# A change to a kernel

A Trainium2 kernel in raw Bass. Each change is traced through the code before it is run; then its result is given, and at the end why.

## The inputs

The reference program's inputs, by name, type and shape:

~~~text
x: float32 [625, 512]
src: int32 [10000]
dst: int32 [10000]
L0_gnn_W1: float32 [512, 512]
L0_gnn_b1: float32 [512]
L0_gnn_W2: float32 [512, 512]
L0_gnn_b2: float32 [512]
L0_ffn_gate_w: float32 [8, 512]
L0_ffn_gate_b: float32 [8]
L0_ffn_w1: float32 [8, 512, 2048]
L0_ffn_b1: float32 [8, 2048]
L0_ffn_w2: float32 [8, 2048, 512]
L0_ffn_b2: float32 [8, 512]
L1_gnn_W1: float32 [512, 512]
L1_gnn_b1: float32 [512]
L1_gnn_W2: float32 [512, 512]
L1_gnn_b2: float32 [512]
L1_ffn_gamma_norm: float32 [512]
L1_ffn_Wq_w: float32 [512, 16384]
L1_ffn_Wq_b: float32 [16384]
L1_ffn_Wkv_w: float32 [512, 2048]
L1_ffn_Wkv_b: float32 [2048]
L1_ffn_aw1_w: float32 [1024, 100]
L1_ffn_aw1_b: float32 [100]
L1_ffn_aw2_w: float32 [100, 100]
L1_ffn_aw2_b: float32 [100]
L1_ffn_wz_g1: float32 [16384]
L1_ffn_wz_w1: float32 [16384, 1024]
L1_ffn_wz_b1: float32 [1024]
L1_ffn_wz_g2: float32 [1024]
L1_ffn_wz_w2: float32 [1024, 512]
L1_ffn_wz_b2: float32 [512]
~~~

## The kernel

This version passes the check below. Parts that the changes do not touch are left out, as marked.

~~~python
import concourse.bass as bass
from concourse import mybir
from contextlib import ExitStack
STOP = None
class Queues:
    def __init__(self):
        self.items = {e: [] for e in ("pe", "v", "a", "g", "sp")}
        self.count = {e: 0 for e in self.items}
        self.signalled = {e: set() for e in self.items}
    def op(self, eng, fn, *waits):
        for w in flat(waits):
            self.items[eng].append(("wait", w))
            if w[0] != "dma":
                self.signalled[w[0]].add(w[1])
        n = self.count[eng]
        self.count[eng] += 1
        self.items[eng].append(("op", fn, n))
        return (eng, n)
    def last(self, eng):
        return (eng, self.count[eng] - 1) if self.count[eng] else None
    def play(self, eng, q, sems):
        value = {e: {n: k + 1 for k, n in enumerate(sorted(s))} for e, s in self.signalled.items()}
# ... lines 23 to 26 left out
                sem, val, key = (w[1], w[2], w[3]) if w[0] == "dma" else (sems[w[0]], value[w[0]][w[1]], w[0])
# ... lines 28 to 34 left out
def flat(ws):
    out = []
    for w in ws:
        if w is None:
            continue
        if isinstance(w, list):
            out += flat(w)
        else:
            out.append(w)
    return out
class Chain:
    def __init__(self, Q, *start):
        self.Q, self.last = Q, list(start)
    def do(self, eng, fn, *waits):
        self.last = [self.Q.op(eng, fn, self.last, *waits)]
        return self.last[0]
    def v(self, fn, *w):
        return self.do("v", fn, *w)
    def a(self, fn, *w):
        return self.do("a", fn, *w)
    def g(self, fn, *w):
        return self.do("g", fn, *w)
    def pe(self, fn, *w):
        return self.do("pe", fn, *w)
def program(nc, I, out):
    f32, f32r, f16, i32 = mybir.dt.float32, mybir.dt.float32r, mybir.dt.float16, mybir.dt.int32
    ALU, ACT, AX = mybir.AluOpType, mybir.ActivationFunctionType, mybir.AxisListType
    Q = Queues()
    T5, P, D, NP = 5, 125, 512, 628
    HALF = NP // 2
    MAXN, EPS = 1.0 - 0.004, 1e-15
    NE, CAP, CS = 8, 93, 94
    BASE = 16512
    ctx = ExitStack()
    with ctx:
        def sem(name):
            return ctx.enter_context(nc.semaphore(name))
        place = {}
        def at(name, shape, dt, off):
            size = 4 if dt in (f32, f32r, i32) else 2
            n = size
            for k in shape[1:]:
                n *= k
            place[name] = off + (n + 31) // 32 * 32
            assert BASE + off + n <= nc.sbuf_usable_end, (name, off, n)
            return nc.alloc_sbuf_tensor_at(name, shape, dt, offset=BASE + off)
        def after(name):
            return place[name]
        PS = ctx.enter_context(nc.psum_tensor("PS", [128, 8, 512], f32))
        esem = {e: sem(f"e_{e}") for e in ("pe", "v", "a", "g")}
        X = at("X", [P, T5, D], f32, 0)
        ident = at("ident", [128, 128], f32, after("X"))
        ones = at("ones", [128, 128], f32, after("ident"))
        SM = at("SM", [128, 512], f32, after("ones"))
# ... lines 89 to 91 left out
        miT = at("miT", [128, 20], f32, after("b1T"))
        hp = at("hp", [128, 8], f32, after("miT"))
        hm = at("hm", [128, 8], f32, after("hp"))
        CTO = after("hm")
        CT = at("CT", [P, T5, NP], f32, CTO)
        RAWO = after("CT")
        RAW = [at(f"RAW{k}", [128, 4, 512], f32, RAWO + 8192 * k) for k in range(8)]
        SCR = RAWO + 8 * 8192
        cols = [0]
        def sm(n):
            c = cols[0]
            cols[0] += n
            assert cols[0] <= 512
            return SM[0:P, c:c + n]
# ... lines 106 to 117 left out
        NFIRST = len(srcs)
# ... lines 119 to 135 left out
        def slot_of(n):
            return n % 8 if n < NFIRST else (n - NFIRST) % 4
# ... lines 138 to 150 left out
        def chunk(n):
            return RAW[slot_of(n)], loaded[n]
        def release(n, *toks):
            slot_free[slot_of(n)] = flat(toks)
            fill()
        ndma = [0]
        def dma(dst, src, *waits, name=None):
            s = sem(f"s_d{ndma[0]}")
            ndma[0] += 1
            Q.op("sp", lambda q: q.dma_start(dst, src).then_inc(s, 16), *waits)
            return ("dma", s, 16, f"d{ndma[0]}")
        def row(name):
            return I[name].rearrange("(a n) -> a n", a=1)
        def barrier():
            toks = [Q.last(e) for e in ("pe", "v", "a", "g")]
            for e in ("pe", "v", "a", "g"):
                for w in flat(toks):
                    if w[0] != e or e != "pe":
                        Q.items[e].append(("wait", w))
                        Q.signalled[w[0]].add(w[1])
            return flat(toks)
        bank = [[] for _ in range(8)]
        def V(fn, *w):
            return Q.op("v", fn, *w)
        def A(fn, *w):
            return Q.op("a", fn, *w)
        def G(fn, *w):
            return Q.op("g", fn, *w)
        def mm(o, l, r, start, stop, *w, skip=False):
            if skip:
                return Q.op("pe", lambda q: q.matmul(o, l, r, start=start, stop=stop, skip_group_check=True), *w)
            return Q.op("pe", lambda q: q.matmul(o, l, r, start=start, stop=stop), *w)
        def tr(o, i, idn, *w):
            return Q.op("pe", lambda q: q.transpose(o, i, idn), *w)
        def tt(o, a, b, op):
            return lambda q: q.tensor_tensor(out=o, in0=a, in1=b, op=op)
        def ts(o, a, s1, s2, op0, op1=None):
            if op1 is None:
                return lambda q: q.tensor_scalar(o, a, s1, None, op0)
            return lambda q: q.tensor_scalar(o, a, s1, s2, op0, op1)
        def stt(o, a, s, b, op0, op1, acc=None):
            if acc is None:
                return lambda q: q.scalar_tensor_tensor(out=o, in0=a, scalar=s, in1=b, op0=op0, op1=op1)
            return lambda q: q.scalar_tensor_tensor(out=o, in0=a, scalar=s, in1=b, op0=op0, op1=op1, accum_out=acc)
        def act(o, i, f, bias=None, scale=None, acc=None):
            kw = {}
            if bias is not None:
                kw["bias"] = bias
            if scale is not None:
                kw["scale"] = scale
            if acc is not None:
                kw["accum_out"] = acc
            return lambda q: q.activation(o, i, f, **kw)
        def cp(o, i):
            return lambda q: q.tensor_copy(o, i)
        def rcp(o, i):
            return lambda q: q.reciprocal(o, i)
        def power(o, i, e):
            return lambda q: q.tensor_tensor(out=o, in0=i, in1=e, op=ALU.pow)
        A0 = SCR
        U = at("U", [P, T5, D], f32, A0)
        UT = at("UT", [128, 4, NP], f32, after("U"))
        WT1 = at("WT1", [128, 4, 512], f32, after("UT"))
        WT2 = at("WT2", [128, 4, 512], f32, after("WT1"))
        M = at("M", [P, T5, D], f32, after("WT2"))
        TT = at("TT", [P, T5, D], f32, after("M"))
        SQ = at("SQ", [128, 4, NP], f32, after("TT"))
        Y1 = at("Y1", [P, D], f32, after("SQ"))
        Y2 = at("Y2", [P, D], f32, after("Y1"))
        JA = at("JA", [128, NP], f32, after("Y2"))
        JV = at("JV", [128, NP], f32, after("JA"))
        NOH = 6
        OH = at("OH", [P, NOH, 2, 626], f16, after("JV"))
# ... lines 224 to 249 left out
        def sqrt_(c, o, i):
            n = i.shape[1]
            c.g(power(o, i, hp[0:i.shape[0], 0:n]), t_const)
        def layernorm(c, U):
            st = sm(30)
            mv = sm(10)
            rs = sm(5)
            for t in range(T5):
                c.v(lambda q, t=t: q.bn_stats(st[:, 6 * t:6 * t + 6], X[:, t, :]))
            for t in range(T5):
                c.v(lambda q, t=t: q.bn_aggr(mv[:, 2 * t:2 * t + 2], st[:, 6 * t:6 * t + 6]))
            c.v(ts(rs, mv[:, 1:10:2], 1e-5, None, ALU.add))
            c.g(power(rs, rs, hm[0:P, 0:5]), t_const)
            for t in range(T5):
                c.v(ts(U[:, t, :], X[:, t, :], mv[:, 2 * t:2 * t + 1], rs[:, t:t + 1], ALU.subtract, ALU.mult))
        def transpose_tokens(src, dst_evac, *w):
            toks = []
            for f in range(4):
                b0, b1 = 2 * f, 2 * f + 1
                for t in range(T5):
                    o = PS[:, b0, P * t:P * t + P] if t < 4 else PS[:, b1, 0:P]
                    tk = tr(o, src[:, t, 128 * f:128 * f + 128], ident[0:P, 0:P], t_id, bank[b0], bank[b1], *w)
                r = dst_evac(f, PS[:, b0, 0:500], PS[:, b1, 0:P], tk)
                bank[b0] = bank[b1] = flat([r])
                toks.append(r)
            return flat(toks)
        def evac_plain(dst):
            def go(f, pa, pb, tk):
                if f % 2:
                    return [A(act(dst[:, f, 0:500], pa, ACT.Copy), tk), A(act(dst[:, f, 500:625], pb, ACT.Copy), tk)]
                return [V(cp(dst[:, f, 0:500], pa), tk), V(cp(dst[:, f, 500:625], pb), tk)]
            return go
# ... lines 282 to 315 left out
        def bias_point(c, Y, d):
            ss, y2, y21 = sm(1), sm(1), sm(1)
            c.a(act(JA[0:P, 0:D], Y[:, :], ACT.Square, acc=ss), d)
            cc, _ = expmap_scale(c, ss, None)
            c.v(ts(Y[:, :], Y[:, :], cc, None, ALU.mult))
            c.a(act(JA[0:P, 0:D], Y[:, :], ACT.Square, acc=y2))
            c.v(ts(y21, y2, 1.0, None, ALU.add))
            return y2, y21
# ... lines 324 to 383 left out
        ch = Chain(Q)
        ch.last = [d_x]
# ... lines 386 to 391 left out
        def weight_T(n, WT, b0):
            W, d = chunk(n)
            toks = []
            for i in range(4):
                b = b0 + i
                for o in range(4):
                    tk = tr(PS[:, b, 128 * o:128 * o + 128], W[:, o, 128 * i:128 * i + 128], ident[:, :], t_id, d, bank[b])
                ev = V(cp(WT[:, i, :], PS[:, b, :]), tk) if i % 2 else A(act(WT[:, i, :], PS[:, b, :], ACT.Copy), tk)
                bank[b] = [ev]
                toks.append(ev)
            release(n, tk)
            return toks
        t_w1 = weight_T(0, WT1, 0)
        t_w2 = weight_T(1, WT2, 4)
        def token_matmul(src, W, b_of, *w):
            out_ = []
            for t in range(T5):
                b = b_of(t)
                for k in range(4):
                    tk = mm(PS[0:P, b, :], src[:, k, P * t:P * t + P], W[:, k, :], k == 0, k == 3, bank[b], *w)
                out_.append(tk)
            return out_
# ... lines 414 to 422 left out
        bank[7] = [t_vec]
# ... lines 424 to 426 left out
        S = sm(5)
# ... lines 428 to 459 left out
        bank[7] = list(ch.last)
        ch.g(power(dis, dis, hm[0:P, 0:5]))
        def scaled(c, S):
            c.v(tt(S, S, dis, ALU.mult))
            for t in range(T5):
                c.v(ts(TT[:, t, :], M[:, t, :], S[:, t:t + 1], None, ALU.mult))
            return list(c.last)
        def aggregate_T(src, *w):
            out_ = []
            for f in range(4):
                for h in range(2):
                    b = 2 * f + h
                    for k in range(T5):
                        tk = mm(PS[:, b, 0:HALF], src[:, k, 128 * f:128 * f + 128], CT[:, k, HALF * h:HALF * h + HALF],
                                k == 0, k == 4, bank[b], *w)
                out_.append(tk)
            return out_
        def pair(f):
            return PS[:, 2 * f:2 * f + 2, 0:HALF]
        def halves(ap):
            return ap.rearrange("p (h n) -> p h n", h=2)
        t_T = scaled(ch, S)
        ag = aggregate_T(TT, t_T, t_ct)
        t_sq = []
# ... lines 484 to 500 left out
        bank[7] = list(ch.last)
# ... lines 502 to 517 left out
        def finish():
            s = sem("s_out")
            Q.op("sp", lambda q: q.dma_start(out.rearrange("(t p) d -> p t d", p=P), X[:, :, :]).then_inc(s, 16), ch.last)
            Q.items["sp"].append(("wait", ("dma", s, 16, "out")))
            for k in range(8):
                Q.items["sp"].append(("wait", ("dma", s_raw[k], slot_count[k], f"raw{k}")))
        def moe():
            bt = barrier()
            cols[0] = 0
            U = at("mU", [P, T5, D], f32, SCR)
            XFH = at("XFH", [P, T5, D], f32r, after("mU"))
            XFL = at("XFL", [P, T5, D], f32r, after("XFH"))
            UT = at("mUT", [128, 4, NP], f32, after("XFL"))
# ... lines 531 to 533 left out
            LG = at("LG", [P, T5, 8], f32, after("gb"))
            WM = at("WM", [P, T5, 8], f32, after("LG"))
            WSP = at("WSP", [P, T5, 8, 2], f32r, after("WM"))
            c4 = at("c4", [P, 2, T5, 64], f32, after("WSP"))
            LT8 = at("LT8", [P, 64], f32, after("c4"))
            WMT = at("WMT", [8, 625], f32, after("LT8"))
            SEL = at("SEL", [8, 8, P], f32, after("WMT"))
            BIGM = at("BIGM", [P, 625], f32, after("SEL"))
            io94 = at("io94", [P, CS], f32, after("BIGM"))
            WB = at("WB", [P, 625], f32, after("io94"))
            JU = at("JU", [P, 625], f32, after("WB"))
            PO = at("PO", [P, T5, CS], f32r, after("JU"))
            PT = at("PT", [CS, 2, 625], f32r, after("PO"))
            XG = at("XG", [128, 2, 4 * CS], f32, after("PT"))
            GE = at("GE", [128, 16, CS], f32, after("XG"))
            B2 = at("B2", [CS, 2, D], f32, after("GE"))
            OT = at("OT", [CS, D], f32, after("B2"))
            OS = at("OS", [CS, 2, D], f32r, after("OT"))
            OSL = at("OSL", [CS, 2, D], f32r, after("OS"))
# ... lines 553 to 582 left out
            def b8(ap):
                return ap.unsqueeze(2).broadcast_to([P, T5, 8])
# ... lines 585 to 605 left out
            ch.v(tt(WM[:, :, :], LG[:, :, :], r8, ALU.add))
            ch.v(cp(WSP[:, :, :, 0], LG[:, :, :]))
            ch.v(tt(WSP[:, :, :, 1], LG[:, :, :], WSP[:, :, :, 0].bitcast(f32), ALU.subtract))
            t_wsp = list(ch.last)
            for t in range(T5):
                o = PS[0:8, 4, P * t:P * t + P] if t < 4 else PS[0:8, 5, 0:P]
                tk = tr(o, WM[:, t, :], ident[0:P, 0:P], ch.last, bank[4], bank[5])
            ch.v(cp(WMT[:, 0:500], PS[0:8, 4, 0:500]), tk)
            t_wmt = [ch.v(cp(WMT[:, 500:625], PS[0:8, 5, 0:P]))]
            bank[4] = bank[5] = t_wmt
            st = {"po": [], "pt": [[], []], "xg": [[], []], "wb": [], "rank": None, "b2": [[], []], "os": [[], []]}
            rk = [SM[0:P, 100 + 10 * k:110 + 10 * k] for k in range(2)]
            sw = [SM[0:CS, 130 + 4 * k:134 + 4 * k] for k in range(2)]
            def rank(e):
                k = e % 2
                for (b, lo, hi) in ((4, 0, 512), (5, 512, 625)):
                    tk = mm(PS[0:P, b, 0:hi - lo], SEL[:, e, :], WMT[:, lo:hi], True, True, t_wmt, t_c, bank[b])
                e1 = A(act(WB[:, 0:512], PS[0:P, 4, :], ACT.Copy), tk, st["wb"])
                e2 = A(act(WB[:, 512:625], PS[0:P, 5, 0:113], ACT.Copy), tk)
                bank[4], bank[5] = [e1], [e2]
                c = Chain(Q)
                for t in range(T5):
                    n = P * (t + 1)
                    c.v(lambda q, t=t: q.tensor_scalar(JU[:, :], WB[:, :], WM[:, t, e:e + 1], None, ALU.is_gt, ALU.add, accum_out=rk[k][:, t:t + 1]), e1, e2)
                    c.v(stt(JU[:, 0:n], WB[:, 0:n], WM[:, t, e:e + 1], BIGM[:, 500 - P * t:625], ALU.is_equal, ALU.mult, acc=rk[k][:, 5 + t:6 + t]))
                st["wb"] = list(c.last)
                c.v(tt(rk[k][:, 0:5], rk[k][:, 0:5], rk[k][:, 5:10], ALU.add))
                for t in range(T5):
                    c.v(ts(PO[:, t, :], io94[:, :], rk[k][:, t:t + 1], None, ALU.is_equal), st["po"] if t == 0 else None)
                st["rank"] = list(c.last)
            def dispatch(e):
                k = e % 2
                for t in range(T5):
                    o = PS[0:CS, 4, P * t:P * t + P] if t < 4 else PS[0:CS, 5, 0:P]
                    tk = tr(o, PO[:, t, :].bitcast(f32), ident[0:P, 0:P], st["rank"], bank[4], bank[5])
                e1 = A(act(PT[:, k, 0:500], PS[0:CS, 4, 0:500], ACT.Copy), tk, st["pt"][k])
                e2 = A(act(PT[:, k, 500:625], PS[0:CS, 5, 0:P], ACT.Copy), tk)
                bank[4], bank[5] = [e1], [e2]
                for t in range(T5):
                    tk = mm(PS[0:CS, 7, 0:2], PO[:, t, :], WSP[:, t, e, :], t == 0, t == 4, t_wsp, bank[7])
                a1 = V(cp(sw[k][:, 0:2], PS[0:CS, 7, 0:2]), tk)
                a2 = V(tt(sw[k][:, 2:3], sw[k][:, 0:1], sw[k][:, 1:2], ALU.add), a1)
                bank[7] = [a1]
                for f in range(4):
                    for t in range(T5):
                        for i, xf in enumerate((XFH, XFL)):
                            tk = mm(PS[:, 6, CS * f:CS * f + CS], xf[:, t, 128 * f:128 * f + 128], PO[:, t, :],
                                    t == 0 and i == 0, t == 4 and i == 1, t_xf, bank[6])
                e3 = V(cp(XG[:, k, :], PS[:, 6, 0:4 * CS]), tk, st["xg"][k])
                bank[6] = [e3]
                st["po"] = [tk]
                return {"xg": [e3], "pt": [e1, e2], "sw": [a2]}
            def load_b2(e):
                return dma(B2[:, e % 2, :], I["L0_ffn_b2"][e:e + 1, :].broadcast_to([CS, D]), bt, st["b2"][e % 2])
            n0 = 2
            rank(0)
# ... lines 662 to 664 left out
            for e in range(NE):
                k = e % 2
                t_ge = []
                for c in range(4):
                    W, d = chunk(n0 + 8 * e + c)
                    b = c % 2
                    for j in range(4):
                        for kk in range(4):
                            tk = mm(PS[:, b, CS * j:CS * j + CS], W[:, kk, 128 * j:128 * j + 128], XG[:, k, CS * kk:CS * kk + CS],
                                    kk == 0, kk == 3, d, now["xg"], bank[b])
                    release(n0 + 8 * e + c, tk)
                    for j in range(4):
                        jj = 4 * c + j
                        g = A(act(GE[:, jj, :], PS[:, b, CS * j:CS * j + CS], ACT.Gelu, bias=b1T[:, 16 * e + jj:16 * e + jj + 1]), tk, ge_free, t_vec)
                    bank[b] = [g]
                    t_ge.append(g)
                st["xg"][k] = [tk]
                if e + 1 < NE:
                    rank(e + 1)
                    d_b2n = load_b2(e + 1)
                for c in range(4):
                    W, d = chunk(n0 + 8 * e + 4 + c)
                    for kk in range(4):
                        tk = mm(PS[0:CS, 2, :], GE[:, 4 * c + kk, :], W[:, kk, :], c == 0 and kk == 0, c == 3 and kk == 3, d, t_ge[c], bank[2])
                    release(n0 + 8 * e + 4 + c, tk)
                ge_free = [tk]
                o1 = V(tt(OT[:, :], PS[0:CS, 2, :], B2[:, k, :], ALU.add), tk, d_b2)
                bank[2] = [o1]
                st["b2"][k] = [o1]
                o2 = V(ts(OT[:, :], OT[:, :], sw[k][:, 2:3], None, ALU.mult), o1, now["sw"])
                o3 = V(cp(OS[:, k, :], OT[:, :]), o2, st["os"][k])
                o4 = V(tt(OSL[:, k, :], OT[:, :], OS[:, k, :].bitcast(f32), ALU.subtract), o3)
                this = now
                if e + 1 < NE:
                    now = dispatch(e + 1)
                    d_b2 = d_b2n
                for t in range(T5):
                    b = 3 if t % 2 else 2
                    mm(PS[0:P, b, :], PT[:, k, P * t:P * t + P], OS[:, k, :], True, False, o3, this["pt"], bank[b])
                    tk = mm(PS[0:P, b, :], PT[:, k, P * t:P * t + P], OSL[:, k, :], False, True, o4)
                    xo = V(tt(X[:, t, :], X[:, t, :], PS[0:P, b, :], ALU.add), tk)
                    bank[b] = [xo]
                st["os"][k] = st["pt"][k] = [tk]
            ch.last = [xo]
        def gnn1():
            bt = barrier()
            cols[0] = 0
            U = at("gU", [P, T5, D], f32, SCR)
            TT = at("gT", [P, T5, D], f32, after("gU"))
            UT = at("gUT", [128, 4, NP], f32, after("gT"))
            BB = at("gB", [P, 2, D], f32, after("gUT"))
            d_b = [dma(BB[:, k, :], row(f"L1_gnn_b{k + 1}").broadcast_to([P, D]), bt) for k in range(2)]
            n0 = 2 + 64
            layernorm(ch, U)
            for t in range(T5):
                ch.v(ts(TT[:, t, :], U[:, t, :], dis[:, t:t + 1], None, ALU.mult))
            t_T = list(ch.last)
            for k in range(2):
                ag = aggregate_T(TT, t_T)
                t_u = []
                for f in range(4):
                    e1 = V(cp(halves(UT[:, f, :]), pair(f)), ag[f]) if f % 2 else A(act(halves(UT[:, f, :]), pair(f), ACT.Copy), ag[f])
                    bank[2 * f] = bank[2 * f + 1] = [e1]
                    t_u.append(e1)
                W, d = chunk(n0 + k)
                mx = token_matmul(UT, W, lambda t: t, t_u, d)
                release(n0 + k, mx[-1])
                for t in range(T5):
                    v1 = V(stt(U[:, t, :], PS[0:P, t, :], dis[:, t:t + 1], BB[:, k, :], ALU.mult, ALU.add), mx[t], d_b[k])
                    bank[t] = [v1]
                    if k == 0:
                        v2 = V(ts(TT[:, t, :], U[:, t, :], 0.0, dis[:, t:t + 1], ALU.max, ALU.mult), v1)
                    else:
                        v2 = V(tt(X[:, t, :], X[:, t, :], U[:, t, :], ALU.add), v1)
                    t_T = [v2]
            ch.last = [v2]
        def ffn1():
            bt = barrier()
            cols[0] = 0
            L, NG, NH = 100, 8, 128
            SC = 1.0 / 128 ** 0.5
            KCH = at("KCH", [128, NG, L], f32r, CTO)
            KCL = at("KCL", [128, NG, L], f32r, after("KCH"))
            QH = at("QH", [128, NP], f32r, after("KCL"))
            QL = at("QL", [128, NP], f32r, after("QH"))
            assert after("QL") <= RAWO
            WS = [[at(f"WS{k}{p}", [128, 2048], f32r, SCR + 8192 * (2 * k + p)) for p in range(2)] for k in range(4)]
            XO = SCR + 65536
            XH = at("XH", [128, 4, NP], f32r, XO)
            XL = at("XL", [128, 4, NP], f32r, after("XH"))
            VO = after("XL")
            VCH = at("VCH", [L, 1024], f32r, VO)
            VCL = at("VCL", [L, 1024], f32r, after("VCH"))
            ATH = at("ATH", [L, NP], f32r, after("VCL"))
            ATL = at("ATL", [L, NP], f32r, after("ATH"))
            ZO = after("ATL")
            ZH = at("ZH", [128, 4, NP], f32r, ZO)
            ZL = at("ZL", [128, 4, NP], f32r, after("ZH"))
            ACC = at("ACC", [128, 8, NP], f32, RAWO + 4 * 8192)
            ZS = at("ZS", [128, NP], f32, after("ACC"))
            ZQ = at("ZQ", [128, NP], f32, after("ZS"))
            EE = [at(f"EE{k}", [P, T5, L], f32, after("ZQ") + 2016 * k) for k in range(2)]
            assert after("EE1") <= SCR
            KK = at("KK", [P, T5, 1024], f32, SCR)
            VV = at("VV", [P, T5, 1024], f32, after("KK"))
            KT = at("KT", [128, 8, NP], f32, after("VV"))
            KB = at("KB", [P, 1024], f32, after("VV"))
            VB = at("VB", [P, 1024], f32, after("KB"))
            assert after("KT") <= XO
            XF = at("XF", [128, 4, NP], f32, VO)
            JF = at("JF", [P, D], f32, after("XF"))
            aw2 = at("aw2", [L, L], f32, after("JF"))
            a2b = at("a2b", [P, L], f32, after("aw2"))
            acol = at("acol", [L, 2], f32, after("a2b"))
            assert after("acol") <= ZO
            U = at("fU", [P, T5, D], f32, ZO)
            U1 = at("U1", [L, 625], f32, after("fU"))
            WX = at("WX", [L, 625], f32, after("U1"))
            aw1 = at("aw1", [128, 8, L], f32, after("WX"))
            assert after("aw1") <= after("ZL")
            d_kb = dma(KB[:, :], row("L1_ffn_Wkv_b")[:, 0:1024].broadcast_to([P, 1024]), bt)
            d_vb = dma(VB[:, :], row("L1_ffn_Wkv_b")[:, 1024:2048].broadcast_to([P, 1024]), bt)
            d_a1 = dma(aw1[:, :, :], I["L1_ffn_aw1_w"].rearrange("(k p) l -> p k l", p=128), bt)
            d_a = [dma(aw2[:, :], I["L1_ffn_aw2_w"], bt),
                   dma(a2b[:, :], row("L1_ffn_aw2_b").broadcast_to([P, L]), bt),
                   dma(acol[:, 0:1], I["L1_ffn_aw1_b"].rearrange("(p a) -> p a", a=1), bt),
                   dma(acol[:, 1:2], I["L1_ffn_aw2_b"].rearrange("(p a) -> p a", a=1), bt)]
            layernorm(ch, U)
            ss = sm(5)
            for t in range(T5):
                ch.a(act(JF[:, :], U[:, t, :], ACT.Square, acc=ss[:, t:t + 1]))
            sqrt_(ch, ss, ss)
            ch.v(ts(ss, ss, 1e-12, None, ALU.max))
            ch.v(rcp(ss, ss))
            ch.v(ts(ss, ss, float(D) ** 0.5, None, ALU.mult))
            for t in range(T5):
                ch.v(ts(U[:, t, :], U[:, t, :], ss[:, t:t + 1], None, ALU.mult))
            t_pad = V(lambda q: q.memset(XF[:, :, 625:NP], 0.0))
            def evac_x(f, pa, pb, tk):
                g = miT[:, f:f + 1]
                a1 = V(ts(XF[:, f, 0:500], pa, g, None, ALU.mult), tk, t_vec)
                a2 = V(ts(XF[:, f, 500:625], pb, g, None, ALU.mult), tk)
                h = A(act(XH[:, f, :], XF[:, f, :], ACT.Copy), a1, a2, t_pad)
                G(tt(XL[:, f, :], XF[:, f, :], XH[:, f, :].bitcast(f32), ALU.subtract), h)
                return [a1, a2]
            t_xf = transpose_tokens(U, evac_x, ch.last)
            t_xs = [Q.last("a"), Q.last("g")]
            n0 = NFIRST - 4
            t_kv = []
            for cb in range(4):
                W, d = chunk(n0 + cb)
                dst, bias = (KK, KB) if cb < 2 else (VV, VB)
                lo = 512 * (cb % 2)
                for t in range(T5):
                    b = (5 * cb + t) % 8
                    for k in range(4):
                        tk = mm(PS[0:P, b, :], XF[:, k, P * t:P * t + P], W[:, k, :], k == 0, k == 3, bank[b], t_xf, d)
                    v1 = V(tt(dst[:, t, lo:lo + 512], PS[0:P, b, :], bias[:, lo:lo + 512], ALU.add), tk, d_kb, d_vb)
                    bank[b] = [v1]
                    t_kv.append(v1)
                release(n0 + cb, tk)
            t_kvmm = tk
# ... lines 827 to 829 left out
            for j in range(8):
                b0 = 2 * (j % 4)
                for t in range(T5):
                    o = PS[:, b0, P * t:P * t + P] if t < 4 else PS[:, b0 + 1, 0:P]
                    tk = tr(o, KK[:, t, 128 * j:128 * j + 128], ident[0:P, 0:P], t_k, bank[b0], bank[b0 + 1])
                if j % 2:
                    e = [A(act(KT[:, j, 0:500], PS[:, b0, 0:500], ACT.Copy), tk, t_v), A(act(KT[:, j, 500:625], PS[:, b0 + 1, 0:P], ACT.Copy), tk)]
                else:
                    e = [V(cp(KT[:, j, 0:500], PS[:, b0, 0:500]), tk, t_v), V(cp(KT[:, j, 500:625], PS[:, b0 + 1, 0:P]), tk)]
                bank[b0], bank[b0 + 1] = [e[0]], [e[1]]
                t_kt += e
            hv = ((0, 313), (313, 625))
            t_u1 = []
            for h, (lo, hi) in enumerate(hv):
                for j in range(8):
                    tk = mm(PS[0:L, h, 0:hi - lo], aw1[:, j, :], KT[:, j, lo:hi], j == 0, j == 7, t_kt, d_a1, bank[h])
                t_u1.append(A(act(U1[:, lo:hi], PS[0:L, h, 0:hi - lo], ACT.Silu, bias=acol[:, 0:1]), tk, d_a))
                bank[h] = [t_u1[-1]]
            W_, W2 = EE
            for h, (lo, hi) in enumerate(hv):
                tk = mm(PS[0:L, 2 + h, 0:hi - lo], aw2[:, :], U1[:, lo:hi], True, True, t_u1, bank[2 + h])
                e = A(act(WX[:, lo:hi], PS[0:L, 2 + h, 0:hi - lo], ACT.Identity, bias=acol[:, 1:2]), tk)
                bank[2 + h] = [e]
            cw = Chain(Q, e)
            wsm = SM[0:L, 200:203]
            cw.v(lambda q: q.tensor_reduce(out=wsm[:, 0:1], in_=WX[:, :], axis=AX.X, op=ALU.max, negate=True))
            cw.a(act(WX[:, :], WX[:, :], ACT.Exp, bias=wsm[:, 0:1], acc=wsm[:, 1:2]))
            cw.v(rcp(wsm[:, 2:3], wsm[:, 1:2]))
            cw.v(ts(WX[:, :], WX[:, :], wsm[:, 2:3], 1.0 / (2 * L), ALU.mult, ALU.mult))
            for t in range(T5):
                tk = mm(PS[0:P, 4, L * t:L * t + L], U1[:, P * t:P * t + P], aw2[:, :], True, True, t_u1, bank[4])
            wl = PS[0:P, 4, 0:500].rearrange("p (t l) -> p t l", t=T5)
            cl = Chain(Q, tk, t_kvmm)
            cl.v(tt(W_[:, :, :], wl, a2b[:, :].unsqueeze(1).broadcast_to([P, T5, L]), ALU.add))
            bank[4] = list(cl.last)
            m5, s5 = sm(5), sm(5)
            def bl(ap):
                return ap.unsqueeze(2).broadcast_to([P, T5, L])
            cl.v(lambda q: q.tensor_reduce(out=m5, in_=W_[:, :, :], axis=AX.X, op=ALU.max))
            cl.v(tt(W_[:, :, :], W_[:, :, :], bl(m5), ALU.subtract))
            cl.a(act(W_[:, :, :], W_[:, :, :], ACT.Exp))
            cl.v(lambda q: q.tensor_reduce(out=s5, in_=W_[:, :, :], axis=AX.X, op=ALU.add))
            cl.v(rcp(s5, s5))
            cl.v(ts(s5, s5, 1.0 / (2 * 625), None, ALU.mult))
            cl.v(tt(W_[:, :, :], W_[:, :, :], bl(s5), ALU.mult))
            for t in range(T5):
                tk = tr(PS[0:P, 5, L * t:L * t + L], WX[:, P * t:P * t + P], ident[0:L, 0:L], cw.last, bank[5])
            cl.v(tt(W_[:, :, :], W_[:, :, :], PS[0:P, 5, 0:500].rearrange("p (t l) -> p t l", t=T5), ALU.add), tk)
            bank[5] = list(cl.last)
            t_W = list(cl.last)
            for g in range(NG):
                b = g // 4
                for t in range(T5):
                    tk = mm(PS[:, b, L * (g % 4):L * (g % 4) + L], KK[:, t, 128 * g:128 * g + 128], W_[:, t, :], t == 0, t == 4, t_W, bank[b])
            kcp = PS[:, 0:2, 0:400]
            kv2 = lambda T: T[:, :, :].rearrange("p (a g) l -> p a (g l)", a=2)
            e1 = A(act(kv2(KCH), kcp, ACT.Copy), tk)
            e2 = V(tt(kv2(KCL), kcp, kv2(KCH).bitcast(f32), ALU.subtract), e1)
            bank[0] = bank[1] = [e2]
            for b in range(2):
                for t in range(T5):
                    tk = mm(PS[0:L, 2 + b, :], W_[:, t, :], VV[:, t, 512 * b:512 * b + 512], t == 0, t == 4, t_W, t_v, bank[2 + b])
            vcp = PS[0:L, 2:4, :]
            vv2 = lambda T: T[:, :].rearrange("p (a n) -> p a n", a=2)
            e3 = A(act(vv2(VCH), vcp, ACT.Copy), tk, t_kvmm, t_xs)
            e4 = V(tt(vv2(VCL), vcp, vv2(VCH).bitcast(f32), ALU.subtract), e3)
            bank[2] = bank[3] = [e4]
            bt2 = barrier()
            t_at0 = [V(lambda q: q.memset(ATH[:, 625:NP].bitcast(f32), 0.0)), V(lambda q: q.memset(ATL[:, 625:NP].bitcast(f32), 0.0))]
            t_zs = G(lambda q: q.memset(ZS[:, :], 0.0))
            ws_free = [[], [], [], []]
            ws_ready = {}
            def piece(kind, b, k):
                n = order[(kind, b)]
                R, d = chunk(n)
                s = b % 2 if kind in (0, 2) else 2 + b % 2
                src = R[:, k, :]
                hi, lo = [WS[s][p][:, 512 * k:512 * k + 512] for p in range(2)]
                a = A(act(hi, src, ACT.Copy), d, ws_free[s])
                g = G(tt(lo, src, hi.bitcast(f32), ALU.subtract), a)
                ws_ready.setdefault((kind, b), []).append(g)
                if k == 3:
                    release(n, a, g)
            for k in range(4):
                piece(0, 0, k)
            def pv(ap):
                return ap.rearrange("p (h n) -> p h n", h=2)
            t_q, t_qmm, t_e, t_at, t_z, t_wzmm = {}, {}, {}, {}, {}, {}
            t_lg, t_atr, t_zmm = {}, {}, {}
            rot = [0]
            mcol = [SM[0:P, 210 + 20 * k:215 + 20 * k] for k in range(2)]
            scol = [SM[0:P, 215 + 20 * k:220 + 20 * k] for k in range(2)]
            rcol = [SM[0:P, 220 + 20 * k:225 + 20 * k] for k in range(2)]
            t_acc = {}
            def z_(h):
                g = h // 16
                for half in range(2):
                    for n, (l, r) in enumerate(((VCH, ATH), (VCH, ATL), (VCL, ATH))):
                        tk = mm(PS[:, 2 + half, 0:HALF], l[:, 128 * g:128 * g + 128], r[:, HALF * half:HALF * half + HALF],
                                n == 0, n == 2, t_at[h], bank[2 + half])
                t_zmm[h] = tk
                s = 2 * ((h // 2) % 2) + h % 2
                old = t_wzmm.get(h // 2 - 2)
                p2 = PS[:, 2:4, 0:HALF]
                a1 = A(act(pv(ZH[:, s, :]), p2, ACT.Copy, scale=g1T[:, h:h + 1]), tk, old)
                a2 = A(act(pv(ZQ[:, :]), p2, ACT.Square), t_zs)
                v1 = V(stt(pv(ZL[:, s, :]), p2, g1T[:, h:h + 1], pv(ZH[:, s, :]).bitcast(f32), ALU.mult, ALU.subtract), a1, a2)
                g1 = G(tt(ZS[:, :], ZS[:, :], ZQ[:, :], ALU.add), a2, Q.last("g"))
                t_z[h] = [a1, v1]
                bank[2] = bank[3] = [a2, v1]
                return g1
            def logits(h):
                g = h // 16
                for t in range(T5):
                    for n, (l, r) in enumerate(((QH, KCH), (QH, KCL), (QL, KCH))):
                        tk = mm(PS[0:P, 4, L * t:L * t + L], l[:, P * t:P * t + P], r[:, g, :], n == 0, n == 2, t_q[h], bank[4])
                t_lg[h] = tk
                k = h % 2
                lg = PS[0:P, 4, 0:500].rearrange("p (t l) -> p t l", t=T5)
                v1 = V(lambda q: q.tensor_reduce(out=mcol[k], in_=lg, axis=AX.X, op=ALU.max, negate=True), tk)
                v2 = V(ts(mcol[k], mcol[k], SC, None, ALU.mult), v1)
                for t in range(T5):
                    a = A(act(EE[k][:, t, :], PS[0:P, 4, L * t:L * t + L], ACT.Exp, bias=mcol[k][:, t:t + 1], scale=SC,
                              acc=scol[k][:, t:t + 1]), v2, t_atr.get(h - 2))
                bank[4] = [a]
                v3 = V(rcp(rcol[k], scol[k]), a)
                t_e[h] = V(tt(EE[k][:, :, :], EE[k][:, :, :], bl(rcol[k]), ALU.mult), v3)
            def q_(h):
                b, j = h // 4, h % 4
                for half in range(2):
                    n = 0
                    for k in range(4):
                        c0 = 512 * k + 128 * j
                        for (w, x) in ((0, XH), (0, XL), (1, XH)):
                            tk = mm(PS[:, half, 0:HALF], WS[b % 2][w][:, c0:c0 + 128], x[:, k, HALF * half:HALF * half + HALF],
                                    n == 0, n == 11, ws_ready[(0, b)], t_xs, bank[half])
                            n += 1
                if j == 3:
                    ws_free[b % 2] = [tk]
                p2 = PS[:, 0:2, 0:HALF]
                a1 = A(act(pv(QH[:, :]), p2, ACT.Identity, bias=bqT[:, h:h + 1]), tk, t_lg.get(h - 1))
                v1 = V(stt(pv(QL[:, :]), p2, bqT[:, h:h + 1], pv(QH[:, :]).bitcast(f32), ALU.add, ALU.subtract), a1)
                bank[0] = bank[1] = [v1]
                t_q[h] = [a1, v1]
            def attT(h):
                k = h % 2
                for t in range(T5):
                    o = PS[0:L, 2, P * t:P * t + P] if t < 4 else PS[0:L, 3, 0:P]
                    tk = tr(o, EE[k][:, t, :], ident[0:P, 0:P], t_e[h], bank[2], bank[3])
                t_atr[h] = tk
                toks = []
                for (b, lo, hi) in ((2, 0, 500), (3, 500, 625)):
                    p = PS[0:L, b, 0:hi - lo]
                    a = A(act(ATH[:, lo:hi], p, ACT.Copy), tk, t_zmm.get(h - 1), t_at0)
                    v = V(tt(ATL[:, lo:hi], p, ATH[:, lo:hi].bitcast(f32), ALU.subtract), a)
                    bank[b] = [v]
                    toks += [a, v]
                t_at[h] = toks
            def wz(r, m, half):
                b = 5 + rot[0] % 3
                rot[0] += 1
                s = 2 + r % 2
                n = 0
                for par in range(2):
                    zs = 2 * (r % 2) + par
                    for (w, z) in ((0, ZH), (0, ZL), (1, ZH)):
                        c0 = 1024 * par + 128 * m
                        tk = mm(PS[:, b, 0:HALF], WS[s][w][:, c0:c0 + 128], z[:, zs, HALF * half:HALF * half + HALF],
                                n == 0, n == 5, ws_ready[(1, r)], t_z[2 * r], t_z[2 * r + 1], bank[b])
                        n += 1
                dst = ACC[:, m, HALF * half:HALF * half + HALF]
                if r == 0:
                    v = V(cp(dst, PS[:, b, 0:HALF]), tk)
                else:
                    v = V(tt(dst, dst, PS[:, b, 0:HALF], ALU.add), tk, t_acc[(m, half)])
                t_acc[(m, half)] = v
                bank[b] = [v]
                if m == 7 and half == 1:
                    t_wzmm[r] = tk
                    ws_free[s] = [tk]
            for i in range(NH + 5):
                tiles = [(m, half) for m in range(4) for half in range(2)]
                r, part = (i - 5) // 2, (i - 5) % 2
                todo = [(r, 4 * part + m, half) for m, half in tiles] if 0 <= r < NH // 2 else []
                if 0 <= i - 3 < NH:
                    t_zs = z_(i - 3)
                if 0 <= i - 1 < NH:
                    logits(i - 1)
                if i < NH:
                    q_(i)
                b, k = (i + 4) // 4, (i + 4) % 4
                if 1 <= b < NH // 4:
                    piece(0, b, k)
                for a in todo[:4]:
                    wz(*a)
                if 0 <= i - 2 < NH:
                    attT(i - 2)
                rr, part = (i - 3) // 2, (i - 3) % 2
                if 0 <= rr < NH // 2:
                    piece(1, rr, 2 * part)
                    piece(1, rr, 2 * part + 1)
                for a in todo[4:]:
                    wz(*a)
            bt3 = barrier()
            OB = at("OB", [P, D], f32, CTO)
            OT = at("OT1", [P, 2, D], f32, after("OB"))
            H1Q = at("H1Q", [128, 8, NP], f32, ZO)
            H1H = at("H1H", [128, 8, NP], f32r, SCR + 32768)
            H1L = at("H1L", [128, 8, NP], f32r, XO)
            d_ob = dma(OB[:, :], row("L1_ffn_wz_b2").broadcast_to([P, D]), bt3)
            for c in range(2):
                for k in range(4):
                    piece(2, c, k)
            for half in range(2):
                tk = mm(PS[:, half, 0:HALF], ones[:, :], ZS[:, HALF * half:HALF * half + HALF], True, True, bank[half])
            cz = Chain(Q, tk)
            cz.v(cp(pv(ZQ[:, :]), PS[:, 0:2, 0:HALF]))
            cz.g(power(ZQ[:, :], ZQ[:, :], hp[:, 0:1].broadcast_to([128, NP])))
            cz.v(ts(ZQ[:, :], ZQ[:, :], 1e-12, None, ALU.max))
            cz.v(rcp(ZQ[:, :], ZQ[:, :]))
            cz.v(ts(ZQ[:, :], ZQ[:, :], float(NH * 128) ** 0.5, None, ALU.mult))
            t_sq, t_h = [], []
            for m in range(8):
                v1 = V(tt(ACC[:, m, :], ACC[:, m, :], ZQ[:, :], ALU.mult), cz.last)
                a1 = A(act(ACC[:, m, :], ACC[:, m, :], ACT.Silu, bias=miT[:, 4 + m:5 + m]), v1)
                t_sq.append(a1)
            for m in range(8):
                a2 = A(act(H1Q[:, m, :], ACC[:, m, :], ACT.Square), t_sq[m])
                a3 = A(act(H1H[:, m, :], ACC[:, m, :], ACT.Copy, scale=miT[:, 12 + m:13 + m]))
                v2 = V(stt(H1L[:, m, :], ACC[:, m, :], miT[:, 12 + m:13 + m], H1H[:, m, :].bitcast(f32), ALU.mult, ALU.subtract), a3)
                t_h += [a3, v2]
            for t in range(T5):
                for m in range(8):
                    tk = mm(PS[0:P, 7, t:t + 1], H1Q[:, m, P * t:P * t + P], ones[:, 0:1], m == 0, m == 7, a2, bank[7])
            r5 = sm(5)
            cr = Chain(Q, tk)
            cr.v(cp(r5, PS[0:P, 7, 0:5]))
            sqrt_(cr, r5, r5)
            cr.v(ts(r5, r5, 1e-12, None, ALU.max))
            cr.v(rcp(r5, r5))
            cr.v(ts(r5, r5, 1024.0 ** 0.5, None, ALU.mult))
            for t in range(T5):
                b = 2 + t
                n = 0
                for m in range(8):
                    for (l, w) in ((H1H, 0), (H1H, 1), (H1L, 0)):
                        tk = mm(PS[0:P, b, :], l[:, m, P * t:P * t + P], WS[m // 4][w][:, 512 * (m % 4):512 * (m % 4) + 512],
                                n == 0, n == 23, t_h, ws_ready[(2, 0)], ws_ready[(2, 1)], bank[b])
                        n += 1
                co = Chain(Q, tk, cr.last, d_ob)
                co.v(stt(OT[:, t % 2, :], PS[0:P, b, :], r5[:, t:t + 1], OB[:, :], ALU.mult, ALU.add), Q.last("v"))
                co.a(act(OT[:, t % 2, :], OT[:, t % 2, :], ACT.Silu))
                co.v(tt(X[:, t, :], X[:, t, :], OT[:, t % 2, :], ALU.add))
            ch.last = list(co.last)
        if STOP == "gnn0":
            finish()
        else:
            moe()
            if STOP == "moe":
                finish()
            else:
                gnn1()
                if STOP != "gnn1":
                    ffn1()
                finish()
        block = ctx.enter_context(nc.Block())
        @block.sync
        def _(q):
            Q.play("sp", q, esem)
        @block.gpsimd
        def _(q):
            Q.play("g", q, esem)
        @block.scalar
        def _(q):
            Q.play("a", q, esem)
        @block.vector
        def _(q):
            Q.play("v", q, esem)
        @block.tensor
        def _(q):
            Q.play("pe", q, esem)
_INS = ['x', 'src', 'dst', 'L0_gnn_W1', 'L0_gnn_b1', 'L0_gnn_W2', 'L0_gnn_b2', 'L0_ffn_gate_w', 'L0_ffn_gate_b',
        'L0_ffn_w1', 'L0_ffn_b1', 'L0_ffn_w2', 'L0_ffn_b2', 'L1_gnn_W1', 'L1_gnn_b1', 'L1_gnn_W2', 'L1_gnn_b2',
        'L1_ffn_gamma_norm', 'L1_ffn_Wq_w', 'L1_ffn_Wq_b', 'L1_ffn_Wkv_w', 'L1_ffn_Wkv_b', 'L1_ffn_aw1_w',
        'L1_ffn_aw1_b', 'L1_ffn_aw2_w', 'L1_ffn_aw2_b', 'L1_ffn_wz_g1', 'L1_ffn_wz_w1', 'L1_ffn_wz_b1',
        'L1_ffn_wz_g2', 'L1_ffn_wz_w2', 'L1_ffn_wz_b2']
def kernel(**inputs):
    import numpy as _np
    import concourse.bacc as _bacc
    from concourse import mybir as _mybir
    from concourse.bass_utils import run_bass_kernel_spmd as _run
    nc = _bacc.Bacc("TRN2", target_bir_lowering=False, num_devices=1)
    arrays, aps = {}, {}
    for name in _INS:
        a = _np.ascontiguousarray(inputs[name])
        arrays[f"in_{name}"] = a
        aps[name] = nc.dram_tensor(f"in_{name}", a.shape, _mybir.dt.from_np(a.dtype), kind="ExternalInput").ap()
    out = nc.dram_tensor("out_0", (625, 512), _mybir.dt.float32, kind="ExternalOutput").ap()
    program(nc, aps, out)
# ... lines 1129 to 1131 left out
~~~

## The check

Each version is built for the chip and then run in the instruction-level simulator with its race detector on. The run must end, and the outputs must be finite and agree with the reference within bounds. A version can fail by a data race, a semaphore race, a deadlock, NaN or inf, wrong values, a read of memory that it has not written, or a refusal by the build. The simulator fills memory that was never written with NaN and refuses most reads of bytes that still belong to an earlier tile. The race detector takes semaphore waits and drains, with what follows from them, as order. Queue order serves between TensorE's matmuls and transposes, except in the row-tile case below; on another engine it does not order a compute instruction's write after an earlier compute instruction's read, whatever the distance. It also counts as data races, when nothing orders them, two engines on one PSUM bank and 32-partition quadrant, reads included; two matmuls from different row tiles of one tiling mode into one bank and quadrant; and two Pool instructions in which different Q7 cores both read or both write the same 16 partitions, the cores being counted from each operand's start partition. A wait on an engine's compute instruction covers its earlier compute instructions. Most reads of SBUF or PSUM bytes last written under another tensor's name are refused, padding included.

## Change 1, to the kernel above

~~~diff
--- before.py
+++ after.py
@@ -1007,6 +1007,32 @@
                 if m == 7 and half == 1:
                     t_wzmm[r] = tk
                     ws_free[s] = [tk]
+            OB = at("OB", [P, D], f32, CTO)
+            OT = at("OT1", [P, 2, D], f32, after("OB"))
+            assert after("OT1") <= after("KCL")
+            RZ = at("RZ", [128, NP], f32, after("KCL"))
+            RY = at("RY", [128, NP], f32, after("RZ"))
+            H1Q = at("H1Q", [128, 8, NP], f32, ZO)
+            H1H = at("H1H", [128, 8, NP], f32r, SCR + 32768)
+            H1L = at("H1L", [128, 8, NP], f32r, XO)
+            t_hid = {}
+            def norm_z(t_zs):
+                for half in range(2):
+                    tk = mm(PS[:, half, 0:HALF], ones[:, :], ZS[:, HALF * half:HALF * half + HALF], True, True, t_zs, bank[half])
+                cz = Chain(Q, tk)
+                cz.v(cp(pv(ZQ[:, :]), PS[:, 0:2, 0:HALF]))
+                bank[0] = bank[1] = list(cz.last)
+                cz.a(act(RZ[:, :], ZQ[:, :], ACT.Sqrt))
+                cz.v(ts(RZ[:, :], RZ[:, :], 1e-12, None, ALU.max))
+                cz.v(rcp(RY[:, :], RZ[:, :]))
+                cz.v(tt(RY[:, :], ZQ[:, :], RY[:, :], ALU.mult))
+                cz.v(tt(RZ[:, :], RZ[:, :], RY[:, :], ALU.add))
+                cz.v(ts(RZ[:, :], RZ[:, :], 0.5, 1e-12, ALU.mult, ALU.max))
+                cz.v(rcp(RZ[:, :], RZ[:, :]))
+                return cz.v(ts(RZ[:, :], RZ[:, :], float(NH * 128) ** 0.5, None, ALU.mult))
+            def hidden(m):
+                v1 = V(tt(ACC[:, m, :], ACC[:, m, :], RZ[:, :], ALU.mult), t_rz, t_acc[(m, 0)], t_acc[(m, 1)])
+                t_hid[m] = A(act(ACC[:, m, :], ACC[:, m, :], ACT.Silu, bias=miT[:, 4 + m:5 + m]), v1)
             for i in range(NH + 5):
                 tiles = [(m, half) for m in range(4) for half in range(2)]
                 r, part = (i - 5) // 2, (i - 5) % 2
@@ -1017,9 +1043,16 @@
                     logits(i - 1)
                 if i < NH:
                     q_(i)
+                if i == NH + 2:
+                    t_rz = norm_z(t_zs)
                 b, k = (i + 4) // 4, (i + 4) % 4
                 if 1 <= b < NH // 4:
                     piece(0, b, k)
+                if NH <= i < NH + 2:
+                    for k in range(4):
+                        piece(2, i - NH, k)
+                if i == NH + 1:
+                    d_ob = dma(OB[:, :], row("L1_ffn_wz_b2").broadcast_to([P, D]), t_lg[NH - 1])
                 for a in todo[:4]:
                     wz(*a)
                 if 0 <= i - 2 < NH:
@@ -1030,57 +1063,41 @@
                     piece(1, rr, 2 * part + 1)
                 for a in todo[4:]:
                     wz(*a)
-            bt3 = barrier()
-            OB = at("OB", [P, D], f32, CTO)
-            OT = at("OT1", [P, 2, D], f32, after("OB"))
-            H1Q = at("H1Q", [128, 8, NP], f32, ZO)
-            H1H = at("H1H", [128, 8, NP], f32r, SCR + 32768)
-            H1L = at("H1L", [128, 8, NP], f32r, XO)
-            d_ob = dma(OB[:, :], row("L1_ffn_wz_b2").broadcast_to([P, D]), bt3)
-            for c in range(2):
-                for k in range(4):
-                    piece(2, c, k)
-            for half in range(2):
-                tk = mm(PS[:, half, 0:HALF], ones[:, :], ZS[:, HALF * half:HALF * half + HALF], True, True, bank[half])
-            cz = Chain(Q, tk)
-            cz.v(cp(pv(ZQ[:, :]), PS[:, 0:2, 0:HALF]))
-            cz.g(power(ZQ[:, :], ZQ[:, :], hp[:, 0:1].broadcast_to([128, NP])))
-            cz.v(ts(ZQ[:, :], ZQ[:, :], 1e-12, None, ALU.max))
-            cz.v(rcp(ZQ[:, :], ZQ[:, :]))
-            cz.v(ts(ZQ[:, :], ZQ[:, :], float(NH * 128) ** 0.5, None, ALU.mult))
-            t_sq, t_h = [], []
+                if i >= NH + 3:
+                    for m in range(4):
+                        hidden(4 * (i - NH - 3) + m)
+            t_end = t_wzmm[NH // 2 - 1]
+            t_o, t_hq = [], []
             for m in range(8):
-                v1 = V(tt(ACC[:, m, :], ACC[:, m, :], ZQ[:, :], ALU.mult), cz.last)
-                a1 = A(act(ACC[:, m, :], ACC[:, m, :], ACT.Silu, bias=miT[:, 4 + m:5 + m]), v1)
-                t_sq.append(a1)
-            for m in range(8):
-                a2 = A(act(H1Q[:, m, :], ACC[:, m, :], ACT.Square), t_sq[m])
-                a3 = A(act(H1H[:, m, :], ACC[:, m, :], ACT.Copy, scale=miT[:, 12 + m:13 + m]))
+                g1 = G(tt(H1Q[:, m, :], ACC[:, m, :], ACC[:, m, :], ALU.mult), t_hid[m], t_end)
+                a3 = A(act(H1H[:, m, :], ACC[:, m, :], ACT.Copy, scale=miT[:, 12 + m:13 + m]), t_hid[m], t_end)
                 v2 = V(stt(H1L[:, m, :], ACC[:, m, :], miT[:, 12 + m:13 + m], H1H[:, m, :].bitcast(f32), ALU.mult, ALU.subtract), a3)
-                t_h += [a3, v2]
+                t_hq.append(g1)
+                for t in range(T5):
+                    for n, (l, w) in enumerate(((H1H, 0), (H1H, 1), (H1L, 0))):
+                        tk = mm(PS[0:P, 2 + t, :], l[:, m, P * t:P * t + P], WS[m // 4][w][:, 512 * (m % 4):512 * (m % 4) + 512],
+                                m == 0 and n == 0, m == 7 and n == 2, a3, v2, ws_ready[(2, m // 4)], bank[2 + t])
+                    t_o = t_o[-4:] + [tk]
             for t in range(T5):
                 for m in range(8):
-                    tk = mm(PS[0:P, 7, t:t + 1], H1Q[:, m, P * t:P * t + P], ones[:, 0:1], m == 0, m == 7, a2, bank[7])
+                    tk = mm(PS[0:P, 0, t:t + 1], H1Q[:, m, P * t:P * t + P], ones[:, 0:1], m == 0, m == 7, t_hq, bank[0])
             r5 = sm(5)
             cr = Chain(Q, tk)
-            cr.v(cp(r5, PS[0:P, 7, 0:5]))
+            cr.v(cp(r5, PS[0:P, 0, 0:5]))
             sqrt_(cr, r5, r5)
             cr.v(ts(r5, r5, 1e-12, None, ALU.max))
             cr.v(rcp(r5, r5))
             cr.v(ts(r5, r5, 1024.0 ** 0.5, None, ALU.mult))
-            for t in range(T5):
-                b = 2 + t
-                n = 0
-                for m in range(8):
-                    for (l, w) in ((H1H, 0), (H1H, 1), (H1L, 0)):
-                        tk = mm(PS[0:P, b, :], l[:, m, P * t:P * t + P], WS[m // 4][w][:, 512 * (m % 4):512 * (m % 4) + 512],
-                                n == 0, n == 23, t_h, ws_ready[(2, 0)], ws_ready[(2, 1)], bank[b])
-                        n += 1
-                co = Chain(Q, tk, cr.last, d_ob)
-                co.v(stt(OT[:, t % 2, :], PS[0:P, b, :], r5[:, t:t + 1], OB[:, :], ALU.mult, ALU.add), Q.last("v"))
-                co.a(act(OT[:, t % 2, :], OT[:, t % 2, :], ACT.Silu))
-                co.v(tt(X[:, t, :], X[:, t, :], OT[:, t % 2, :], ALU.add))
-            ch.last = list(co.last)
+            oc = []
+            for t in range(T5):
+                v1 = V(stt(OT[:, t % 2, :], PS[0:P, 2 + t, :], r5[:, t:t + 1], OB[:, :], ALU.mult, ALU.add),
+                       t_o[t], cr.last, d_ob, oc[t - 2] if t >= 2 else None)
+                a1 = A(act(OT[:, t % 2, :], OT[:, t % 2, :], ACT.Silu), v1)
+                if t >= 1:
+                    oc.append(V(tt(X[:, t - 1, :], X[:, t - 1, :], OT[:, (t - 1) % 2, :], ALU.add), prev))
+                prev = a1
+            oc.append(V(tt(X[:, 4, :], X[:, 4, :], OT[:, 0, :], ALU.add), prev))
+            ch.last = oc
         if STOP == "gnn0":
             finish()
         else:
~~~

### Trace

1. Hunks in order.
 - Hunk 1, before the loop: OB, OT1, H1Q, H1H and H1L are allocated earlier. RZ and RY are new, from `after("KCL")`. `norm_z` (banks 0 and 1, ZS, ZQ, RZ, RY) and `hidden` (ACC, t_hid) are new.
 - Hunk 2, in the loop: `norm_z` at i=130, `piece(2, ...)` at i=128 and 129, the OB DMA at i=129.
 - Hunk 3: `hidden` at i=131 and 132. `bt3` is gone. H1Q is made on Pool, the output matmuls go m-outer into banks 2..6, the row sums go to bank 0, and the tail is pipelined through `oc`.

2. Addresses.
 - KCH and KCL are 8·100·4 = 3200 bytes each, so 6400. OB 2048 + OT 4096 = 6144, and the new assert holds.
 - RZ is 628·4 = 2512, padded to 2528, the same as QH. So RZ lies on QH and RY on QL, below RAWO by the old assert.
 - H1Q is 20096 bytes = ZH + ZL (10048 each). H1L is XH + XL. H1H covers SCR+32768..52864, that is WS2 and part of WS3.
 - No overlay is read under its old name later if the orders below hold.

3. Does RZ/RY overwrite QH/QL too early? The last `q_` is i=127, the last reader `logits(127)` at i=128. `norm_z` runs at i=130; its first V op waits `tk`, a later PE matmul, and that covers the logits matmuls. The ACT Sqrt waits that V copy, which also covers V's old read of QH. RZ is written in full (628 columns) before any read, and RY by `rcp(RY, RZ)` before the multiply. Closed by `cz = Chain(Q, tk)`.

4. ZS and ZQ. At i=130 `t_zs = z_(127)` comes first, and the new matmuls wait `t_zs`, the Pool add that reads ZQ and writes ZS. Chained Pool adds precede it through `Q.last("g")`. The V copy into ZQ waits the matmul, so Pool's read is finished. Banks 0 and 1 wait `bank[half]`, the QL op of `q_(127)`, which itself waited ACT's read. No bank collision.

5. Values in `norm_z`. s≈sqrt(z), RY = z/s, RZ = (s + z/s)/2: one Newton step, which shrinks the table error the Trainium skill gives for Sqrt. Then reciprocal and times 128, as before. Pad columns: is 0·inf possible? ATH/ATL pads are zero, so z=0; s becomes 1e-12, RY 0, RZ 5e-13, clamped to 1e-12, reciprocal 1e12, times 128 = 1.28e14. ACC pads are 0, and 0 times that is 0. Finite.

6. `piece(2, ...)`. i=128: b=0, s=0, WS[0]; `ws_free[0]` is the last matmul of h=123 (b=30). i=129: b=1, WS[1], `ws_free[1]` from h=127, already emitted. The last `piece(0, 31, 3)` was at i=123, so nothing refills those slots. The Pool half waits ACT's copy, which waits `ws_free`. Reusing `k` as loop variable is harmless: it is not read later in that trip.

7. Are the RAW chunks loaded at i=128? `order` and `fill` are left out. Slots go modulo 4. `piece(1, r)` runs at i=2r+3 and 2r+4: (1,61) ends at 126, (1,62) runs at 127 and 128, (1,63) at 129 and 130. If the last four chunks are (1,62), (1,63), (2,0), (2,1), each has its own slot and the previous user was released by i=126, before i=128. Releasing (2,0) ahead of (1,62) then has no load behind it. The printed lines show no fault here; the unseen order remains a small residue.

8. OB DMA at i=129 waits `t_lg[NH - 1]`, set at i=128. That covers every KCH read by PE; V's read of KCH was before `bt2`. Every wait names an earlier emitted op, so the sp queue cannot close a cycle.

9. `hidden`. i=131: r=63, part 0, wz on m=0..3 both halves, then hidden(0..3). i=132: part 1, hidden(4..7). The V multiply waits `t_rz`, `t_acc[(m, 0)]` and `t_acc[(m, 1)]`, which are the r=63 tokens. Silu waits the multiply. `t_rz` exists from i=130.

10. Without `bt3`, what guards the overlays? `t_end = t_wzmm[63]` is set at i=132 with m=7, half=1, the last PE read of WS2, WS3, ZH and ZL, and after all XH/XL reads. Pool's H1Q write waits it; `a3` (H1H) waits it; `v2` (H1L) waits `a3`. V's reads of ZH and Pool's reads of WS hi parts finished before, because wz waited `t_z` and `ws_ready`. Closed by `t_hid[m], t_end`.

11. Legality of the Pool op: all SBUF f32, start partition 0, so each core stays on its own partitions and no PSUM is touched. ACC is only read by Pool, ACT and V there.

12. Output matmuls. Bank 2+t starts at m=0, n=0 and stops at m=7, n=2: five open groups, each in its own bank, so no `first_mm` clears another's bits. First waits: banks 2 and 3 [a2, v1] of z_(127); bank 4 the last Exp (which followed V's reduce); banks 5 and 6 the last wz evacuation. Weights wait `ws_ready[(2, m // 4)]`. `t_o = t_o[-4:] + [tk]` leaves the m=7 tokens for t=0..4.

13. Bank 0 row sums wait `t_hq` and `bank[0]`, which is the copy in `norm_z`. The five column groups run one after another, so clearing bits keeps the finished data. V reads after `tk`.

14. Tail. t=0: stt, Silu. t=1: stt into OT[1], then X0 appended as oc[0]. t=2 writes OT[0] waiting oc[0], which read it. t=3 waits oc[1], t=4 waits oc[2]. Each X add waits `prev`, the Silu of t−1, before `prev` changes. The last add reads OT[0] with the Silu of t=4. `r5` is covered by `cr.last`, OB by `d_ob`. `finish` waits all of oc.

15. Weighing: no race, early read or wrong value was found. The riskiest new access is the write of H1H/H1Q/H1L over WS, ZH/ZL and XH/XL with the barrier gone, closed by `t_end = t_wzmm[NH // 2 - 1]`. The remaining doubt is the unseen load order in step 7. The version is expected to pass.

Verdict before the run: it passes the check (chance of passing: 88 in 100).

### Result

The version passed the check.

## Why change 1 passed

A near version failed with a data race:

~~~text
RaceCondition: Single-core race (core 0)
READ(ACC_134) without proper synchronization with prior op WRITE(ACC_134) which is Activation instruction #1949, but this READ is only synchronized with Activation instructions through #1948.
Prior Instruction I-4755 : ACT Activation wait:S[e_v]>=2850 out=[dt.float32@ACC_134_set:[[5024, 128], [1, 628]]] in=[dt.float32@ACC_134_set:[[5024, 128], [1, 628]], dt.float32@miT_56_set+4:[[20, 128], [1, 1]], 1, 0] func=ActivationFunctionType.Silu  update:S[e_a]++1
[cut]
~~~

From that version to this one:

~~~diff
--- before.py
+++ after.py
@@ -1071,5 +1071,5 @@
             for m in range(8):
                 g1 = G(tt(H1Q[:, m, :], ACC[:, m, :], ACC[:, m, :], ALU.mult), t_hid[m], t_end)
-                a3 = A(act(H1H[:, m, :], ACC[:, m, :], ACT.Copy, scale=miT[:, 12 + m:13 + m]), t_end)
+                a3 = A(act(H1H[:, m, :], ACC[:, m, :], ACT.Copy, scale=miT[:, 12 + m:13 + m]), t_hid[m], t_end)
                 v2 = V(stt(H1L[:, m, :], ACC[:, m, :], miT[:, 12 + m:13 + m], H1H[:, m, :].bitcast(f32), ALU.mult, ALU.subtract), a3)
                 t_hq.append(g1)
~~~

The place most easily broken is a ScalarE read of ACC behind ScalarE's own write on the same queue. `hidden(m)` writes `ACC[:, m, :]` with a Silu on ScalarE, and `a3` then reads the same bytes on ScalarE. What keeps it right is `t_hid[m]` in the waits of `a3`.

The near version waited only for `t_end`, a TensorE matmul that does not depend on the Silu. Its message names the prior write as an Activation with Silu on ACC and says the read is synchronized only through #1948, not #1949. The write's printed pattern has no offset, so it is m = 0; the reader is likely `a3` at m = 0, the access whose wait differs.

The kernel before the change had `a2 = A(act(H1Q...Square), t_sq[m])` directly ahead of `a3` on the same queue, so that wait covered `a3` too. Moving the square to Pool as `g1` took the wait to another queue.

The deciding rule is the check's: only waits and drains order ScalarE instructions, queue order does not. The Trainium skill's VectorE page reports a ScalarE accumulator output read stale as the next op's `scale` when no semaphore lies between, but that is for consecutive ops; here seven other activations lie between the Silu and `a3`, so the page does not show a real hazard for this pair. This exact full-tile case is not run on a chip.

The trace in hindsight. The closest is step 10, which quotes `t_hid[m], t_end` but argues only the overlays through `t_end`; step 9 stops at the Silu waiting for the multiply. No step asks whether `a3` is ordered behind the Silu on its own engine, and step 15 ranks the overlays as riskiest, so the risk that the near version met was left unexamined. Step 7 rested on the left-out `order` and `fill`; the pass settles that doubt for the simulator. The recounts hold: RZ and RY at 2528 bytes each lie on QH and QL, 6144 is below 6400, `t_wzmm[63]` is set at i = 132, and `piece(1, 62, ...)` spans i = 127 and 128.

To carry over. When a change moves an instruction to another engine, list the waits it carried and check which neighbours on the old queue relied on them, including a ScalarE read of what ScalarE itself just wrote.
